# A change to a kernel

A Trainium2 kernel in raw Bass. Each change is traced through the code before it is run; then its result is given, and at the end why.

## The inputs

From the reference program:

~~~python
kernel_name = 'mk_gnn_resnorm_d2_gnn_r8_44e15b'
~~~

The reference program's inputs, by name, type and shape:

~~~text
x: float32 [6250, 128]
src: int32 [100000]
dst: int32 [100000]
edge_type_8: int32 [100000]
L0_gnn_bases: float32 [3, 4, 128, 128]
L0_gnn_comp: float32 [3, 8, 4]
L0_gnn_root: float32 [3, 128, 128]
L0_gnn_bias: float32 [3, 128]
L0_gnn_bn_weight: float32 [2, 128]
L0_gnn_bn_bias: float32 [2, 128]
L1_gnn_W_in: float32 [128, 64]
L1_gnn_b_in: float32 [64]
L1_gnn_W_out: float32 [64, 128]
L1_gnn_b_out: float32 [128]
~~~

## The kernel

This version passes the check below. Parts that the changes do not touch are left out, as marked.

~~~python
from contextlib import ExitStack
import numpy as np
import concourse.bass as bass
from concourse import mybir
ALU = mybir.AluOpType
ACT = mybir.ActivationFunctionType
F32 = mybir.dt.float32
F16 = mybir.dt.float16
BF16 = mybir.dt.bfloat16
I32 = mybir.dt.int32
N, E, D, H = 6250, 100000, 128, 64
R, BASES, LAYERS, HOPS = 8, 4, 3, 3
EPS = 1e-5
BW = 512
NB = -(-N // BW)
NP = NB * BW
NBLK = -(-N // 128)
# ... lines 18 to 21 left out
CH = 4
HI = BW // 128
NODST = 1048576.0
PER = 7
# ... lines 26 to 37 left out
DG = 8
# ... lines 39 to 41 left out
SH = SU // 2
# ... lines 43 to 49 left out
LIST_TILES = -(-(E + EP * DUMMIES) // 128)
# ... lines 51 to 61 left out
NCELL = NB * NBLK
PERIOD = 16
NF = (LIST_TILES - 1) // PERIOD
CELLS_UP = 128 * -(-NCELL // 128)
CK = CELLS_UP // 128
NM = LIST_TILES + NCELL - 1
NMP = 4 * -(-NM // 4)
MT = -(-NM // 128)
MW = (512, 512, NMP - 1024)
# ... lines 71 to 90 stand in the diff
def build(nc, x, src, dst, etype, bases, comp, root, bias, bn_w, bn_b, w_in, b_in, w_out, b_out, out):
    with ExitStack() as ctx:
        def sb(name, shape, dt=F32):
            return ctx.enter_context(nc.sbuf_tensor(name, shape, dt))
# ... lines 95 to 103 left out
        counts_dram = dram("counts", (128, NSLOT * BW), F16)
# ... lines 105 to 111 left out
        visit_src = sb("visit_src", [128, NVP], I32)
        visit_tile = sb("visit_tile", [128, VB], I32)
        visit_pack = sb("visit_pack", [1, NVW], I32)
        edge_area = sb("edge_area", [128, 6 * EC])
        unsorted = sb("unsorted", [1, 1], I32)
        next_dst = sb("next_dst", [EP, 2], I32)
# ... lines 118 to 126 left out
        iota = sb("iota", [128, BW])
# ... lines 128 to 132 left out
        iota16 = sb("iota16", [128, BW], F16)
# ... lines 134 to 139 left out
        zeros16 = sb("zeros16", [128, BW], F16)
        eps = sb("eps", [128, 1])
        stage_addr = sb("stage_addr", [EP, SU], I32)
# ... lines 143 to 145 left out
        tile_last_i = sb("tile_last_i", [EP, PER, 2], I32)
# ... lines 147 to 151 left out
        carry16 = sb("carry16", [128, 256], F16)
        cell_f = sb("cell_f", [128, 6, 2 * CK])
        cell_i = sb("cell_i", [128, 2, 2 * CK], I32)
        first_key = sb("first_key", [128, 3, LT])
# ... lines 156 to 162 stand in the diff
        moments = sb("moments", [128, 2])
        affine = sb("affine", [128, 4])
        node_stats = sb("node_stats", [128, 2, HI, 6])
        node_moments = sb("node_moments", [128, NBLK, 2])
        deviation = sb("deviation", [128, NBLK])
        def part(buf, at, cols, rows=EP, dt=F32):
            v = buf[0:rows, at:at + cols]
            return v if dt is F32 else v.bitcast(dt)
# ... lines 171 to 176 left out
        key_address = part(edge_area, SORT, CHUNKS, dt=I32)
        sorted_keys = part(edge_area, 4 * EC, SORT)
        assert SORT + CHUNKS <= 2 * EC
        src_i = part(bufD, 0, EC, dt=I32)
        dst_i = part(bufD, EC, EC, dt=I32)
        type_i = part(bufD, 2 * EC, EC, dt=I32)
        bucket_i = part(bufD, 3 * EC, EC, dt=I32)
        block_i = part(bufD, 4 * EC, EC, dt=I32)
# ... lines 185 to 187 left out
        group_i = part(bufD, 3 * EC, EC, dt=I32)
        low_i = part(bufD, 4 * EC, EC, dt=I32)
# ... lines 190 to 192 left out
        same = part(cur, 0, EC)
# ... lines 194 to 201 left out
        AT = 6 * EC
# ... lines 203 to 208 left out
        dst_rel = bufD[:, 0:NMP]
        src_rel = bufD[:, NMP:2 * NMP]
# ... lines 211 to 222 left out
        AT = 64 * CK
# ... lines 224 to 230 left out
        seg_row, forced_row, flag_row = (bufE[0:1, j * SEG:(j + 1) * SEG] for j in range(3))
        cell_row, tile_row, last_row = (cur[0:1, AT + j * 1536:AT + j * 1536 + n] for j, n in enumerate((SEG, 1536, SEG)))
        assert AT + 3 * 1536 <= NP and AT + LT * 128 <= 2752
        store_at = edge_area[0:1, 2 * EC:2 * EC + NMP].bitcast(I32)
        tile_keys = bufE[:, 0:MT * 128]
        tile_dst = bufE[:, MT * 128:2 * MT * 128]
        dst_hot = bufE[:, 0:DR * 64].bitcast(F16).rearrange("p (r n) -> p r n", r=DR)
        AT = DR * 64
        src_hot = bufE[:, AT:AT + SR * 256].bitcast(F16).rearrange("p (r n) -> p r n", r=SR)
        AT += SR * 256
        kept = bufE[:, AT:AT + KR * 256].bitcast(F16).rearrange("p (r n) -> p r n", r=KR)
# ... lines 242 to 256 left out
        psum = ctx.enter_context(nc.psum_tensor("psum", [128, 8, 512], F32))
        edges_in, params_in, rows_in, bases_in = sem("edges_in"), sem("params_in"), sem("rows_in"), sem("bases_in")
        constants = sem("constants")
        dve_step = sem("dve_step")
        empty_set, empty_out = sem("empty_set"), sem("empty_out")
# ... lines 262 to 279 left out
        src_hot_ready = sem("src_hot_ready")
        block_summed, block_carried, block_kept = sem("block_summed"), sem("block_carried"), sem("block_kept")
        block_stored = [sem(f"block_stored{r}") for r in range(KR)]
# ... lines 283 to 298 left out
        extras_made, extras_folded, sums_clear = sem("extras_made"), sem("extras_folded"), sem("sums_clear")
# ... lines 300 to 311 left out
        chunk = [slice(c * BW, (c + 1) * BW) for c in range(NB)]
        live = [slice(c * BW, min((c + 1) * BW, N)) for c in range(NB)]
        NXT = -(-NBLK // 4)
# ... lines 315 to 332 stand in the diff
            return BW if w < NB - 1 else LASTW
        def visits(k, v=0):
            return NV * k + v
# ... lines 336 to 346 left out
        def pair_column(pack, q):
            by = 6 * (q % 4) - 7
            return ((pack << -by) if by < 0 else (pack >> by)) & (COLS - 128)
# ... lines 350 to 358 left out
        def _(sp):
            sp.dma_start(bases_sb[:, :, :], bases[0].rearrange("b i o -> i b o")).then_inc(bases_in, 16)
            sp.dma_start(comp_sb[:, :], comp.rearrange("(a l) r b -> a (l r b)", a=1).to_broadcast([128, LAYERS * R * BASES])).then_inc(bases_in, 16)
# ... lines 362 to 369 left out
            sp.dma_start(rows[:, 0:full, :], x[0:full * 128, :].rearrange("(b p) d -> p b d", p=128)).then_inc(rows_in, 16)
            sp.dma_start(rows[0:LAST, full, :], x[full * 128:N, :]).then_inc(rows_in, 16)
            sp.wait_ge(empty_set, 4)
# ... lines 373 to 378 stand in the diff
            for layer in range(LAYERS - 1):
                sp.dma_start(bn_sb[:, 0, layer:layer + 1], bn_w[layer].rearrange("(o a) -> o a", a=1)).then_inc(params_in, 16)
                sp.dma_start(bn_sb[:, 1, layer:layer + 1], bn_b[layer].rearrange("(o a) -> o a", a=1)).then_inc(params_in, 16)
            for half in range(2):
                here = slice(half * H, (half + 1) * H)
                sp.dma_start(w_in_sb[:, here], w_in).then_inc(params_in, 16)
                sp.dma_start(w_out_sb[here, :], w_out).then_inc(params_in, 16)
                sp.dma_start(b_in_sb[here, :], b_in.rearrange("(p a) -> p a", a=1)).then_inc(params_in, 16)
# ... lines 387 to 394 left out
                                 table_stage[:, n % 4, :]).then_inc(table_out[n % 4], 16)
            def store_blocks(k):
                last = blocks_built(k + 1)
# ... lines 398 to 407 stand in the diff
            sp.wait_ge(keys_written, 16 * CHUNKS)
            sp.wait_ge(x_turned, NXT)
            sp.dma_start(list_rows, key_list[0:LIST_ROWS, :].rearrange("(j p n) w -> p j (n w)", j=LT, p=128)).then_inc(list_in, 16)
            for layer in range(1, LAYERS):
                if layer == 1:
                    sp.wait_ge(weights_ready, layer)
                    sp.dma_start(bases_sb[:, :, :], bases[layer].rearrange("b i o -> i b o")).then_inc(bases_in, 16)
# ... lines 415 to 420 stand in the diff
                store_blocks(layer)
            sp.wait_ge(deg_done, 1)
            sp.dma_start(inv_sqrt_dram.rearrange("(b n) -> b n", b=NBLK), deg_out).then_inc(deg_out_s, 16)
            sp.wait_ge(scale_clear, 1)
            for r in range(KR):
                sp.wait_ge(block_stored[r], 16 * len(range(r, NM, KR)))
            sp.wait_ge(deg_out_s, 16)
            def load_scale():
                sp.dma_start(bufE[0:H, 0:NROW], inv_sqrt_dram.rearrange("(a n) -> a n", a=1).to_broadcast([H, NROW])).then_inc(scale_in, 16)
            load_scale()
            sp.wait_ge(ln_back, NB)
            for hop in range(HOPS):
                for w in range(NB):
# ... lines 434 to 436 left out
                    for g in range(HG):
# ... lines 438 to 440 left out
                        at = (NBLK * w + HB * g) * BW
                        sp.dma_start(counts_in[:, n % RING, :, 0:cols],
# ... lines 443 to 449 stand in the diff
            for m in range(NXT):
                sp.wait_ge(ln_rows, NB + m + 1)
# ... lines 452 to 460 left out
        def _(pool):
# ... lines 462 to 466 left out
            g.memset(ones[:, :], 1.0).then_inc(constants, 1)
            g.memset(ones16[:, :], 1.0).then_inc(constants, 1)
            g.memset(ident[:, :], 0.0).then_inc(constants, 1)
            g.memset(ident16[:, :], 0.0).then_inc(constants, 1)
            g.memset(zeros16[:, :], 0.0).then_inc(constants, 1)
            g.memset(eps[:, :], EPS).then_inc(constants, 1)
            g.memset(mean_w[:, :], 1.0 / D).then_inc(constants, 1)
            g.iota(iota[:, :], [[1, BW]], base=0, channel_multiplier=0, allow_small_or_imprecise_dtypes=True).then_inc(constants, 1)
            g.iota(iota16[:, :], [[1, BW]], base=0, channel_multiplier=0, allow_small_or_imprecise_dtypes=True).then_inc(constants, 1)
            g.memset(carry16[:, :], 0.0).then_inc(constants, 1)
            g.iota(iota_rows[:, :], [[128, VB]], base=0, channel_multiplier=1, allow_small_or_imprecise_dtypes=True).then_inc(constants, 1)
            g.iota(iota_visit[:, :], [[1, NVP]], base=0, channel_multiplier=0, allow_small_or_imprecise_dtypes=True).then_inc(constants, 1)
            pool.wait_ge(constants, 12)
            for m in (ident, ident16, carry16[:, 128:256]):
                g.affine_select(out=m[:, 0:128], in_=m[:, 0:128], compare_op=ALU.not_equal, fill=1.0, base=0,
                                pattern=[[-1, 128]], channel_multiplier=1).then_inc(constants, 1)
            g.affine_select(out=earlier[:, :], in_=ones[:, :], compare_op=ALU.is_gt, fill=0.0, base=0,
                            pattern=[[1, 128]], channel_multiplier=-1).then_inc(constants, 1)
            g.memset(norm[:, :], 0.0).then_inc(constants, 1)
# ... lines 486 to 489 left out
            def place_dst(n):
                def turn(i, peeled=False):
                    for h in range(2):
                        if not peeled:
                            pool.wait_ge(written_dst[h], 16 * SH * i + 16 * SH * NSI * n)
                        here = slice(h * SH, (h + 1) * SH)
                        g.tensor_copy(stage_addr[:, here], address[:, bass.ds(SU * i + h * SH, SH)]).then_inc(placing, 1)
                        g.tensor_copy(stage_pay[:, here, :], payload[:, bass.ds(SU * i + h * SH, SH), :]).then_inc(placing, 1)
# ... lines 498 to 505 left out
            def visit(k):
                if k == 0:
                    pool.wait_ge(visits_ready, 1)
                for v in range(NV):
# ... lines 510 to 512 left out
                    g.indirect_dma_start(out=msg[:, n % MV, :], out_offset=None, in_=msg_table,
                                         in_offset=bass.IndirectOffsetOnAxis(ap=visit_src[:, v:v + 1], axis=0)).then_inc(visit_in[n % MV], 16)
            def load_tiles():
                pool.wait_ge(tiles_planned, 1)
                for j in range(MT):
                    g.indirect_dma_start(out=tile_keys[:, 128 * j:128 * j + 128], out_offset=None,
                                         in_=key_list[0:LIST_ROWS, :].rearrange("(t n) w -> t (n w)", n=128 // PAD),
                                         in_offset=bass.IndirectOffsetOnAxis(ap=tile_of[:, j:j + 1], axis=0)).then_inc(rows_of_tiles_in, 16)
            pool.wait_ge(empty_out, EMPTY_OUT)
# ... lines 522 to 535 left out
            for j in range(VB):
                g.indirect_dma_start(out=runs[:, j, :, :].rearrange("p e w -> p (e w)"), out_offset=None,
                                     in_=visit_rows.rearrange("(t e) w -> t (e w)", e=128),
                                     in_offset=bass.IndirectOffsetOnAxis(ap=visit_tile[:, j:j + 1], axis=0)).then_inc(tiles_in, 16)
# ... lines 540 to 546 left out
        def _(act):
            a = nc.scalar
            def build(k):
                first, last = blocks_built(k), blocks_built(k + 1)
                for m in range(first, last):
                    act.wait_ge(block_carried, m + 1)
                    if m >= KR:
                        act.wait_ge(block_stored[m % KR], 16 * (m // KR))
                    a.copy(kept[:, m % KR, :], psum[:, 4 + m % 3, :]).then_inc(block_kept, 1)
# ... lines 556 to 569 left out
            act.wait_ge(constants, CONSTANTS)
# ... lines 571 to 574 left out
            act.wait_ge(empty_out, EMPTY_OUT)
# ... lines 576 to 594 left out
            def deviations(n, c):
                act.wait_ge(ln_var, NB * n + c + 1)
                bl = blocks_of[c]
                here = slice(bl[0], bl[-1] + 1)
                a.activation(deviation[:, here], node_moments[:, here, 1], ACT.Sqrt, bias=eps[:, 0:1]).then_inc(ln_std, 1)
            act.wait_ge(deg_out_s, 16)
            for c in range(NB + 3):
                if c < NB:
                    deviations(0, c)
                if 2 <= c < NB + 2:
                    act.wait_ge(ln_back, c - 1)
                    at, w = (c - 2) * BW, len(blocks_of[c - 2]) * 128
                    a.copy(xT[:, at:at + w], psum[:, 4 + c % 2, 0:w]).then_inc(ln_out, 1)
                if c >= 3:
                    at = c - 3
                    act.wait_ge(proj_mm, at + 1)
                    a.activation(cur[0:H, chunk[at]], psum[0:H, 6 + at % 2, :], ACT.Identity, bias=b_in_sb[0:H, 0:1]).then_inc(proj_kept, 1)
                    a.activation(bufD[H:2 * H, chunk[at]], psum[H:2 * H, 6 + at % 2, :], ACT.Identity, bias=b_in_sb[H:2 * H, 0:1]).then_inc(first_kept, 1)
            for hop in range(HOPS):
                for m in range(HG):
                    n = HG * hop + m
                    here = slice(m * HB, m * HB + HB)
# ... lines 617 to 619 left out
                    a.copy(parts[:, here, 0:H], psum[:, 4 + m % 4, 0:HB * H].rearrange("p (b n) -> p b n", n=H)).then_inc(hop_kept, 1)
                    act.wait_ge(rest_ready, n + 1)
                    a.copy(parts[:, here, H:2 * H], rest.rearrange("p (b n) -> p b n", n=H)).then_inc(hop_low, 1)
# ... lines 623 to 628 left out
        def _(pe):
            t = nc.tensor
            pe.wait_ge(constants, CONSTANTS)
# ... lines 632 to 648 left out
            def sum_ranks():
                pe.wait_ge(plan_ready, 1)
                with pe.If(pe.value_load(unsorted[0:1, 0:1], min_val=0, max_val=1)):
                    for number, buckets in ((1, 128), (2, NBLK)):
                        pe.wait_ge(rank_counted, number)
# ... lines 654 to 682 left out
            def turn_tops():
                pe.wait_ge(tops_ready, 1)
                t.matmul(psum[0:NF, 6, 0:1], tops[0:1, :], ones[0:1, 0:1], start=True, stop=True).then_inc(tops_turned, 1)
# ... lines 686 to 735 left out
            def table_blocks(layer, source, first, last_block):
                for nb in range(first, last_block):
# ... lines 738 to 755 left out
                    t.matmul(psum[:, c % 6, :], root_sb[:, layer, :], source[:, chunk[c]], start=True, stop=True).then_inc(root_mm, 1)
            def degree(block, low, **flags):
                return t.matmul(psum[0:NBLK, 7, 0:128], block, low, skip_group_check=True, **flags)
# ... lines 759 to 781 stand in the diff
                    if c >= len(banks):
                        pe.wait_ge(visit_added, pairs(k, pairs_of(c - len(banks))[-1] + 1))
                    for v in chunk_of(c):
                        n = visits(k, v)
                        at = v % CH // 2 * W2
                        pe.wait_ge(visit_ready, n + 1)
                        pe.wait_ge(visit_in[n % MV], visit_loads(k, v))
                        t.matmul(psum[:, banks[c % len(banks)], at:at + W2], msg[:, n % MV, :], visit_sel[:, n % SV, :],
# ... lines 790 to 795 left out
                    if batch is not None:
# ... lines 797 to 805 left out
            def turn_group(hop, m):
                pe.wait_ge(hop_scaled, NB * hop + group_end(m))
                if m >= 4:
                    pe.wait_ge(parts_ready, HG * hop + m - 3)
# ... lines 810 to 813 left out
            def hop_sums(hop):
                flat = parts.rearrange("p b n -> p (b n)")
                for w in range(NB):
                    at, cols = NB * hop + w, cols_of(w)
                    if w == EXTRA_END + 2 and hop < HOPS - 1:
                        for m in range(4):
                            turn_group(hop + 1, m)
                    if at >= 2:
                        pe.wait_ge(sums_folded, at - 1)
                    for g in range(HG):
                        n = chunk_number(hop, w, g)
                        if w == 0:
                            pe.wait_ge(parts_ready, HG * hop + g + 1)
                        pe.wait_ge(counts_read[n % RING], 16 * (n // RING + 1))
                        for j in range(HB):
                            b = HB * g + j
                            for i in range(3):
                                s = 3 * b + i
                                half = slice(s % 2 * H, s % 2 * H + H)
                                last = t.matmul(psum[half, at % 2, 0:cols], parts[:, b, i * H:(i + 1) * H], counts_in[:, n % RING, j, 0:cols],
                                                start=s < 2, stop=s >= 3 * NBLK - 2)
                        last.then_inc(counts_used, 1)
                        if w == 0 and g + 4 < HG:
# ... lines 837 to 843 stand in the diff
                            column = pe.value_load(extra_at[0:1, 0, e:e + 1], min_val=0, max_val=(NBLK - 1) * PARTS)
                            bank = 4 + 2 * (x % 2)
                            t.matmul(psum[:, bank, :], flat[:, bass.ds(column, 2 * H)], extra_in[:, x % XR, :], start=True, stop=True)
                            t.matmul(psum[:, bank + 1, :], flat[:, bass.ds(column + H, 2 * H)], extra_in[:, x % XR, :],
# ... lines 848 to 890 left out
            degree(zeros16[0:EP, 0:NBLK], zeros16[0:EP, 0:128], start=False, stop=True).then_inc(degrees, 1)
# ... lines 892 to 913 left out
        def _(dve):
            v = nc.vector
            steps = [0]
            def link(ins):
                steps[0] += 1
                ins.then_inc(dve_step, 1)
                dve.wait_ge(dve_step, steps[0])
            def make_weights(layer):
# ... lines 922 to 924 left out
                for b in range(BASES):
                    for r in range(R):
                        at = (layer * R + r) * BASES + b
# ... lines 928 to 941 left out
            dve.wait_ge(constants, CONSTANTS)
            count, groups, totals, upto, starts, offsets, steps_of, left = (small[:, j, :] for j in range(8))
# ... lines 944 to 989 left out
            def find_addresses():
# ... lines 991 to 1006 left out
                v.tensor_tensor(key_address, found, iota[0:EP, 0:CHUNKS], ALU.add).then_inc(places_ready, 1)
# ... lines 1008 to 1011 left out
            def find_lasts():
                shape = [EP, NBLK, PER]
                block = tile_last_i[:, :, 0]
                upto = in_bucket[:, 0:NBLK * PER].rearrange("p (n j) -> p n j", j=PER)
# ... lines 1016 to 1020 left out
            def plan_visits():
                nb = NBLK - 1
                row, column = cuts_f[:, 0, 0:nb], cuts_f[0:nb, 1, 0:1]
                link(v.scalar_tensor_tensor(out=column, in0=psum[0:nb, 7, 128:129], scalar=1.0, in1=iota_rows[0:nb, 0:1], op0=ALU.add, op1=ALU.add))
                link(v.tensor_scalar(reached, iota_visit[0:nb, :], column, None, ALU.is_ge))
                v.scalar_tensor_tensor(out=row, in0=psum[:, 7, 64:64 + nb], scalar=1.0, in1=iota[:, 0:nb], op0=ALU.add, op1=ALU.add).then_inc(blocks_ready, 1)
# ... lines 1027 to 1031 left out
                v.tensor_scalar(visit_tile[:, :], tile_f, float(NETP - 1), None, ALU.min).then_inc(visits_planned, 1)
# ... lines 1033 to 1046 left out
            def find_slots(step, buckets, counts, starts, number):
# ... lines 1048 to 1050 left out
                dve.wait_ge(rank_summed, number)
# ... lines 1052 to 1162 left out
            def find_norms():
                missing = shares[:, 1, :, :]
                dve.wait_ge(shares_summed, 1)
                link(v.tensor_tensor(missing, psum[0:EP, 7, 0:2 * R].rearrange("p (j t) -> p j t", j=2), missing, ALU.subtract))
# ... lines 1167 to 1171 left out
            def split_sources():
                link(v.tensor_scalar(group_i, low_i, 7, None, ALU.logical_shift_right))
# ... lines 1174 to 1182 left out
            number, window, first_of, cell_key, tops_below, tiles_below = (cell_f[:, j, :] for j in range(6))
# ... lines 1184 to 1186 left out
            least_i = first_key[:, 1, :].bitcast(I32)
            firsts = psum[:, 4:6, :].rearrange("p b n -> p (b n)")
            cell_of, window_of, forced, extra_window, extra_block = (extra_f[0:NF, j, :] for j in range(5))
# ... lines 1190 to 1198 stand in the diff
                    link(v.tensor_scalar(iota_m[:, BW * k:BW * k + BW], iota[:, :], float(BW * k), None, ALU.add))
                link(v.tensor_copy(number[:, 0:CK], iota_rows[:, 0:CK]))
                link(v.tensor_scalar(number[:, CK:2 * CK], iota_rows[:, 0:CK], -1.0, 0.0, ALU.add, ALU.max))
                link(v.tensor_scalar(window, number, 1338.0, None, ALU.mult))
                link(v.tensor_copy(whole, window))
                link(v.tensor_scalar(shifted, whole, 16, None, ALU.logical_shift_right))
                link(v.tensor_copy(window, shifted))
                link(v.scalar_tensor_tensor(out=first_of, in0=window, scalar=-float(NBLK), in1=number, op0=ALU.mult, op1=ALU.add))
                link(v.scalar_tensor_tensor(out=cell_key, in0=window, scalar=float(CELL_STEP), in1=first_of, op0=ALU.mult, op1=ALU.add))
                link(v.tensor_scalar(first_of, first_of, 0.0, None, ALU.is_equal))
                dve.wait_ge(list_in, 16)
                link(v.tensor_reduce(least, list_rows, mybir.AxisListType.X, ALU.min))
                link(v.tensor_scalar(least_i, least.bitcast(I32), 16, 1023, ALU.logical_shift_right, ALU.bitwise_and))
                link(v.tensor_copy(first_cell, least_i))
                wide = [128, LT, 128]
                v.tensor_tensor(spread_keys, ident[:, :].unsqueeze(1).to_broadcast(wide), first_cell.unsqueeze(2).to_broadcast(wide), ALU.mult).then_inc(firsts_ready, 1)
            def find_cuts():
                dve.wait_ge(firsts_spread, 1)
                v.tensor_copy(tops[:, :], firsts[:, PERIOD:PERIOD * NF + 1:PERIOD]).then_inc(tops_ready, 1)
# ... lines 1218 to 1220 left out
                for k in range(2 * CK):
                    link(v.tensor_scalar(at_most[:, 0:NF], tops[:, :], cell_key[:, k:k + 1], 0.0, ALU.is_lt, ALU.add, accum_out=tops_below[:, k:k + 1]))
                link(v.tensor_scalar(cut, cut, -1.0, 0.0, ALU.add, ALU.max))
                link(v.tensor_tensor(cut, cut, number[:, 0:CK], ALU.add))
                link(v.tensor_tensor(extra_steps, tops_below[:, CK:2 * CK], tops_below[:, 0:CK], ALU.subtract))
            def find_reach():
# ... lines 1227 to 1248 left out
                v.tensor_scalar(tall[:, 0:CK, :], first_of[:, 0:CK].unsqueeze(2).to_broadcast(wide), float(jump - 128), 128.0, ALU.mult, ALU.add).then_inc(reach_ready, 1)
            def keep_dst_row():
                dve.wait_ge(rows_spread, 1)
                dve.wait_ge(rows_out, 16)
                for i, w in enumerate(MW):
                    link(v.tensor_scalar(dst_rel[:, BW * i:BW * i + w], psum[:, 4 + i, 0:w], -float(jump), None, ALU.add))
                link(v.memset(seg_row, 0.0))
                v.tensor_copy(tall[:, 0:CK, 0], extra_steps).then_inc(rows_taken, 1)
                dve.wait_ge(rows_taken, 1)
            def keep_row(row, number):
                dve.wait_ge(rows_spread, number)
# ... lines 1260 to 1262 left out
                dve.wait_ge(rows_taken, number)
            def find_tiles():
                dve.wait_ge(rows_spread, 4)
                for i, w in enumerate(MW):
                    link(v.tensor_scalar(flag_row[:, BW * i:BW * i + w], psum[0:1, 4 + i, 0:w], 0.0, None, ALU.is_gt))
                link(v.tensor_tensor(cell_row[:, m], seg_row[:, m], forced_row[:, m], ALU.subtract))
                link(v.memset(tile_row, 0.0))
                link(v.scalar_tensor_tensor(out=tile_row[:, m], in0=iota_m[0:1, m], scalar=1.0, in1=cell_row[:, m], op0=ALU.add, op1=ALU.subtract))
                v.tensor_scalar(tile_row[:, m], tile_row[:, m], float(LIST_TILES - 1), None, ALU.min).then_inc(row_ready, 1)
                dve.wait_ge(row_ready, 1)
            def find_slots_of_blocks():
# ... lines 1274 to 1285 stand in the diff
                link(v.memset(seg_row, 0.0))
                link(v.tensor_scalar(seg_row[:, 1:NM], last_row[:, 0:NM - 1], 0.0, None, ALU.is_equal))
                by_round = seg_row.rearrange("p (n j) -> p n j", j=ROUND)
                packed = flag_row[:, 0:NPK]
                link(v.tensor_copy(packed, by_round[:, :, ROUND - 1]))
                for j in range(ROUND - 2, -1, -1):
# ... lines 1292 to 1298 stand in the diff
                link(v.memset(cur[:, N:NP], 0.0))
            def plan_step(c):
                if c == PLAN[0]:
# ... lines 1302 to 1308 left out
                elif c == PLAN[4]:
                    keep_row(seg_row, 2)
                elif c == PLAN[5]:
                    link(v.memset(forced_row, 0.0))
                    keep_row(forced_row, 3)
# ... lines 1314 to 1319 left out
            def keep_rows_of_tiles():
                dve.wait_ge(rows_of_tiles_in, 16 * MT)
                keys, of_dst = tile_keys.bitcast(I32), tile_dst.bitcast(I32)
                link(v.tensor_scalar(of_dst, keys, LOW_BITS, (1 << DST_BITS + 4) - 1, ALU.logical_shift_right, ALU.bitwise_and))
# ... lines 1324 to 1327 left out
                for i, w in enumerate(MW):
                    here = slice(BW * i, BW * i + w)
                    link(v.tensor_tensor(dst_rel[:, here], psum[:, i, 0:w], dst_rel[:, here], ALU.subtract))
                    link(v.tensor_copy(src_rel[:, here], psum[:, 3 + i, 0:w]))
                v.tensor_scalar(dst_rel, dst_rel, 30000.0, None, ALU.min).then_inc(build_ready, 1)
                dve.wait_ge(build_ready, 1)
            def keep_visits():
# ... lines 1335 to 1348 left out
                for h, (lo, hi) in enumerate(((0, BW), (BW, NVP))):
                    last = v.tensor_copy(norm[:, lo:hi], psum[:, 4 + h, 0:hi - lo])
# ... lines 1351 to 1359 left out
            def visit(k):
# ... lines 1361 to 1365 left out
                def select(c):
                    for at in chunk_of(c):
                        n, q = visits(k, at), at // 2
                        if n >= SV:
                            dve.wait_ge(visit_summed, n - SV + 1)
                        to, low = visit_sel[:, n % SV, :], visit_dst[:, at:at + 1]
                        v.tensor_scalar(to, iota[:, 0:W2], low, norm[:, at:at + 1], ALU.is_equal, ALU.mult).then_inc(visit_ready, 1)
                def spread_sources(c):
# ... lines 1374 to 1381 stand in the diff
                        return
                    if batch >= 2:
                        dve.wait_ge(degrees, batch - 1)
                    u, here = degree_hot[:, batch % 2, :, :], slice(DG * batch, DG * batch + DG)
                    for to, high, n in ((u[:, :, 0:NBLK], src_block, NBLK), (u[:, :, NBLK + 1:NBLK + 129], src_low, 128)):
                        last = v.tensor_tensor(to, high[:, here].unsqueeze(2).to_broadcast([EP, DG, n]),
                                               iota16[0:EP, 0:n].unsqueeze(1).to_broadcast([EP, DG, n]), ALU.is_equal)
                    last.then_inc(degree_ready, 1)
                def add(c, pack):
                    banks = BANKS
                    dve.wait_ge(visit_summed, visits(k, chunk_of(c)[-1]) + 1)
                    for q in pairs_of(c):
                        column, at = pair_column(pack, q), q % 2 * W2
                        if pairs(k, q):
                            dve.wait_ge(visit_added, pairs(k, q))
                        to = agg_and[:, bass.ds(column, W2)]
                        v.tensor_tensor(to, to, psum[:, banks[c % len(banks)], at:at + W2], ALU.add).then_inc(visit_added, 1)
                lag = LAG
                for c in range(NQ + lag):
# ... lines 1401 to 1404 left out
                    if c >= lag:
                        at = c - lag
                        if at % 2 == 0:
                            pack = dve.value_load(visit_pack[0:1, at // 2:at // 2 + 1], min_val=0, max_val=64 ** 4 - 1)
                        add(at, pack)
# ... lines 1410 to 1412 left out
            def split_group(hop, m):
                n = HG * hop + m
                here = slice(m * HB, m * HB + HB)
# ... lines 1416 to 1419 left out
                v.tensor_tensor(rest_of, psum[:, 4 + m % 4, 0:HB * H].rearrange("p (b n) -> p b n", n=H), parts[:, here, 0:H], ALU.subtract).then_inc(rest_ready, 1)
                dve.wait_ge(hop_low, n + 1)
                v.tensor_tensor(parts[:, here, 2 * H:3 * H], rest_of, parts[:, here, H:2 * H], ALU.subtract).then_inc(parts_ready, 1)
# ... lines 1423 to 1426 left out
            def fold_extras(hop, w, to):
                for g in range(HG):
# ... lines 1429 to 1435 stand in the diff
                    dve.wait_ge(sums_folded, NB * hop + w)
                    bank = 4 + 2 * (x % 2)
                    fold(to[:, bass.ds(column, BW)], (psum[H:2 * H, bank + 1, :], psum[H:2 * H, bank, :], psum[0:H, bank, :]), extras_folded)
# ... lines 1439 to 1445 stand in the diff
                dve.wait_ge(sums_folded, NB * hop + w + 1)
                for c in range(0 if w == EXTRA_END else w, w + 1):
                    v.tensor_tensor(scaled[:, chunk[c]], of[:, chunk[c]], scale[:, chunk[c]], ALU.mult).then_inc(hop_scaled, 1)
            def normalise(n, other):
# ... lines 1450 to 1462 left out
                def scale_rows(c):
                    dve.wait_ge(ln_std, base + c + 1)
                    bl = blocks_of[c]
                    here = deviation[:, bl[0]:bl[-1] + 1]
                    link(v.reciprocal(here, here))
# ... lines 1468 to 1481 left out
            for layer in range(LAYERS):
# ... lines 1483 to 1497 left out
                v.tensor_tensor(affine[:, 3:4], bn_sb[:, 1, layer:layer + 1], affine[:, 0:1], ALU.subtract).then_inc(affine_ready, 1)
# ... lines 1499 to 1556 left out
~~~

## The check

Each version is built for the chip and then run in the instruction-level simulator with its race detector on. The run must end, and the outputs must be finite and agree with the reference within bounds. A version can fail by a data race, a semaphore race, a deadlock, NaN or inf, wrong values, a read of memory that it has not written, or a refusal by the build. The simulator fills memory that was never written with NaN and refuses most reads of bytes that still belong to an earlier tile. The race detector takes semaphore waits and drains, with what follows from them, as order. Queue order serves between TensorE's matmuls and transposes, except in the row-tile case below; on another engine it does not order a compute instruction's write after an earlier compute instruction's read, whatever the distance. It also counts as data races, when nothing orders them, two engines on one PSUM bank and 32-partition quadrant, reads included; two matmuls from different row tiles of one tiling mode into one bank and quadrant; and two Pool instructions in which different Q7 cores both read or both write the same 16 partitions, the cores being counted from each operand's start partition. A wait on an engine's compute instruction covers its earlier compute instructions. Most reads of SBUF or PSUM bytes last written under another tensor's name are refused, padding included.

## Change 1, to the kernel above

~~~diff
--- before.py
+++ after.py
@@ -71,20 +71,23 @@
 ROUND = 16
 NPK = -(-NM // ROUND)
 SEG = NPK * ROUND
-NSLOT = NCELL + NF + 4
-TRASH = NCELL + NF
+NX = NF + 1
+HALF = -(-NM // 2)
+NSLOT = NCELL + NX + 4
+TRASH = NCELL + NX
 DR = 12
 SR = 12
 KR = 4
-STORES = 8
+STORES = 16
 HB = 7
 HG = NBLK // HB
 RING = 4
 XR = 4
 PARTS = 3 * H
 LASTW = 128
-EXTRA_END = -(-NF // HG)
+EXTRA_END = -(-NX // HG)
 assert N - (NB - 1) * BW <= LASTW and NBLK == HB * HG and EXTRA_END + 2 < NB and NMP <= 1536
+assert HALF % 2 == 0 and NMP == 2 * HALF
 assert LAYERS * NQ // 6 >= EC // DG and NV % 2 == 0 and NVP <= 128 * VB
 assert EC + DUMMIES <= SORT and N <= NO_DST and BW == 1 << LOW_BITS and NBLK < CELL_STEP
 assert R == 1 << TYPE_BITS and N <= 1 << GROUP_BITS and EC % SU == 0 and NBLK <= 64
@@ -156,7 +159,9 @@
         tops = sb("tops", [128, NF])
         extra_f = sb("extra_f", [128, 8, 1])
         extra_i = sb("extra_i", [128, 2, 1], I32)
-        extra_at = sb("extra_at", [1, 2, NF], I32)
+        extra_at = sb("extra_at", [1, 2, NX], I32)
+        split_f = sb("split_f", [1, 4])
+        split_i = sb("split_i", [1, 2], I32)
         tile_of = sb("tile_of", [128, MT], I32)
         carry_pack = sb("carry_pack", [1, NPK], I32)
         stats = sb("stats", [128, NB, 6])
@@ -315,18 +320,20 @@
         CONSTANTS = 17
         EMPTY_PER = (128 * NETP - E) // 32
         assert 32 * EMPTY_PER == 128 * NETP - E
-        EMPTY_OUT = 32
+        EMPTY_OUT = 48
         PARAMS = 8 + LAYERS + 2 * (LAYERS - 1)
         blocks_of = [range(4 * m, min(4 * m + 4, NBLK)) for m in range(NXT)]
         def blocks_built(k, c=0):
             return NM * (NQ * (k - 1) + c) // (2 * NQ)
         def built(k, c):
             return range(blocks_built(k, c), blocks_built(k, c + 1)) if k else range(0)
+        def place_of(m):
+            return HALF * (m % 2) + m // 2
         def chunk_number(hop, w, g=0):
             return (NB * hop + w) * HG + g
         def extra_of(w, g):
             n = HG * (w - 1) + g
-            return n if 0 <= n < NF else None
+            return n if 0 <= n < NX else None
         def group_end(m):
             return min((m + 1) * HB * 128 - 1, NP - 1) // BW + 1
         def cols_of(w):
@@ -373,6 +380,8 @@
             sp.dma_start(visit_rows[E:128 * NETP, :].rearrange("(p n) w -> p (n w)", p=32),
                          staging[0:32, 0:3 * EMPTY_PER]).then_inc(empty_out, 16)
             sp.dma_start(key_list[0:LIST_ROWS, :].rearrange("(p n) w -> p (n w)", p=128), no_keys).then_inc(empty_out, 16)
+            sp.wait_ge(constants, 12)
+            sp.dma_start(counts_dram[:, (NCELL + NF) * BW:(NCELL + NX) * BW], zeros16[:, :]).then_inc(empty_out, 16)
             sp.dma_start(root_sb[:, :, :], root.rearrange("l i o -> i l o")).then_inc(params_in, 16)
             for layer in range(LAYERS):
                 sp.dma_start(bias_sb[:, layer:layer + 1], bias[layer].rearrange("(o a) -> o a", a=1)).then_inc(params_in, 16)
@@ -398,10 +407,14 @@
                 for m in range(blocks_built(k), last):
                     if m % STORES == 0 or m == blocks_built(k):
                         upto = min(m - m % STORES + STORES, last)
-                        addresses = nc.values_load_multi_w_load_instructions(
-                            store_at[0:1, m:upto], engines=(mybir.EngineType.SP,))[1]
-                        begin = m
-                    at = addresses[m - begin]
+                        addresses = {}
+                        for first in (m, m + 1):
+                            here = range(first, upto, 2)
+                            if here:
+                                lo = place_of(first)
+                                addresses.update(zip(here, nc.values_load_multi_w_load_instructions(
+                                    store_at[0:1, lo:lo + len(here)], engines=(mybir.EngineType.SP,))[1]))
+                    at = addresses[m]
                     sp.wait_ge(block_kept, m + 1)
                     sp.dma_start(counts_dram[:, bass.ds(at, BW)], kept[:, m % KR, :]).then_inc(block_stored[m % KR], 16)
             table(0)
@@ -415,6 +428,7 @@
                 table(layer)
                 if layer == 1:
                     sp.wait_ge(tiles_planned, 1)
+                    sp.wait_ge(empty_out, EMPTY_OUT)
                 if layer + 1 < LAYERS:
                     sp.wait_ge(weights_ready, layer + 1)
                     sp.dma_start(bases_sb[:, :, :], bases[layer + 1].rearrange("b i o -> i b o")).then_inc(bases_in, 16)
@@ -443,7 +457,7 @@
                                      counts_dram[:, at:at + HB * BW].rearrange("p (b n) -> p b n", n=BW)[:, :, 0:cols]).then_inc(counts_read[n % RING], 16)
                         e = extra_of(w, g)
                         if e is not None:
-                            number = NF * hop + e
+                            number = NX * hop + e
                             if number >= XR:
                                 sp.wait_ge(extras_used, number - XR + 1)
                             sp.dma_start(extra_in[:, number % XR, :], counts_dram[:, (NCELL + e) * BW:(NCELL + e + 1) * BW]).then_inc(extra_read[number % XR], 16)
@@ -759,23 +773,22 @@
             def visit(k):
                 pe.wait_ge(root_kept, NB * (k + 1))
                 banks = BANKS
-                carry = [None]
+                carry = [None, None]
                 def count_block(m):
+                    stream, at = m % 2, place_of(m)
                     pe.wait_ge(src_hot_ready, m + 1)
-                    if m >= 3:
-                        pe.wait_ge(block_kept, m - 2)
                     t.matmul(psum[:, 4 + m % 3, :], dst_hot[:, m % DR, :], src_hot[:, m % SR, :],
                              start=True, stop=False).then_inc(block_summed, 1)
-                    if m % ROUND == 0 or carry[0] is None:
-                        carry[0] = pe.value_load(carry_pack[0:1, m // ROUND:m // ROUND + 1], min_val=0, max_val=2 ** ROUND - 1)
-                    if m == 0:
-                        last = t.matmul(psum[:, 4, :], carry16[:, 0:128], zeros16[:, :], start=False, stop=True)
+                    if at % ROUND == 0 or carry[stream] is None:
+                        carry[stream] = pe.value_load(carry_pack[0:1, at // ROUND:at // ROUND + 1], min_val=0, max_val=2 ** ROUND - 1)
+                    if m < 2:
+                        last = t.matmul(psum[:, 4 + m % 3, :], carry16[:, 0:128], zeros16[:, :], start=False, stop=True)
                     else:
-                        by = 7 - m % ROUND
-                        column = ((carry[0] << by) if by >= 0 else (carry[0] >> -by)) & 128
+                        by = 7 - at % ROUND
+                        column = ((carry[stream] << by) if by >= 0 else (carry[stream] >> -by)) & 128
                         pe.compute_val(column * 2)
-                        pe.wait_ge(block_kept, m)
-                        last = t.matmul(psum[:, 4 + m % 3, :], carry16[:, bass.ds(column, 128)], kept[:, (m - 1) % KR, :], start=False, stop=True)
+                        pe.wait_ge(block_kept, m - 1)
+                        last = t.matmul(psum[:, 4 + m % 3, :], carry16[:, bass.ds(column, 128)], kept[:, (m - 2) % KR, :], start=False, stop=True)
                     last.then_inc(block_carried, 1)
                 def sums(c):
                     blocks = list(built(k, c))
@@ -837,7 +850,7 @@
                             turn_group(hop, g + 4)
                         e = extra_of(w, g)
                         if e is not None:
-                            x = NF * hop + e
+                            x = NX * hop + e
                             pe.wait_ge(extra_read[x % XR], 16 * (x // XR + 1))
                             if x >= 2:
                                 pe.wait_ge(extras_folded, x - 1)
@@ -1190,9 +1203,9 @@
             top_i, part_i = extra_i[0:NF, 0, :], extra_i[0:NF, 1, :]
             jump = (1 << DST_BITS) - 128 * (NBLK - 1)
             m = slice(0, NMP)
-            by_four = [1, NMP // 4, 4]
-            trash = iota[0:1, 0:4].unsqueeze(1).to_broadcast(by_four)
-            slot = forced_row[:, m].rearrange("p (n j) -> p n j", j=4)
+            by_two = [1, HALF // 2, 2]
+            trash = [iota[0:1, 2 * j:2 * j + 2].unsqueeze(1).to_broadcast(by_two) for j in range(2)]
+            slot = [forced_row[:, HALF * j:HALF * j + HALF].rearrange("p (n j) -> p n j", j=2) for j in range(2)]
             def find_firsts():
                 dve.wait_ge(x_turned, NXT)
                 for k in range(3):
@@ -1274,12 +1287,29 @@
                 link(v.memset(last_row, 0.0))
                 link(v.tensor_tensor(last_row[:, 0:NM - 1], seg_row[:, 0:NM - 1], seg_row[:, 1:NM], ALU.is_lt))
                 link(v.memset(last_row[:, NM - 1:NM], 1.0))
+                link(v.memset(last_row[:, HALF - 1:HALF], 1.0))
                 link(v.tensor_tensor(forced_row[:, m], forced_row[:, m], cell_row[:, m], ALU.subtract))
                 link(v.scalar_tensor_tensor(out=forced_row[:, m], in0=forced_row[:, m], scalar=float(NCELL), in1=flag_row[:, m], op0=ALU.add, op1=ALU.mult))
                 link(v.tensor_tensor(forced_row[:, m], forced_row[:, m], cell_row[:, m], ALU.add))
-                link(v.scalar_tensor_tensor(out=slot, in0=slot, scalar=-float(TRASH + 1), in1=trash, op0=ALU.add, op1=ALU.subtract))
+                after, rest_of_piece = slice(HALF, NM), flag_row[:, HALF:NM]
+                link(v.tensor_scalar(rest_of_piece, seg_row[:, after], seg_row[:, HALF - 1:HALF], None, ALU.is_equal))
+                link(v.scalar_tensor_tensor(out=rest_of_piece, in0=forced_row[:, after], scalar=-float(NCELL + NX), in1=rest_of_piece,
+                                            op0=ALU.add, op1=ALU.mult))
+                link(v.tensor_tensor(forced_row[:, after], forced_row[:, after], rest_of_piece, ALU.subtract))
+                cell, product, split_window, split_block = (split_f[:, j:j + 1] for j in range(4))
+                link(v.tensor_scalar(cell, cell_row[:, HALF - 1:HALF], -1.0, None, ALU.add))
+                link(v.tensor_scalar(product, cell, 1338.0, None, ALU.mult))
+                link(v.tensor_copy(split_i[:, 0:1], product))
+                link(v.tensor_scalar(split_i[:, 1:2], split_i[:, 0:1], 16, None, ALU.logical_shift_right))
+                link(v.tensor_copy(split_window, split_i[:, 1:2]))
+                link(v.scalar_tensor_tensor(out=split_block, in0=split_window, scalar=-float(NBLK), in1=cell, op0=ALU.mult, op1=ALU.add))
+                link(v.tensor_scalar(extra_at[:, 0, NF:NX], split_block, float(PARTS), None, ALU.mult))
+                link(v.tensor_scalar(extra_at[:, 1, NF:NX], split_window, float(BW), None, ALU.mult))
+                for j in range(2):
+                    link(v.scalar_tensor_tensor(out=slot[j], in0=slot[j], scalar=-float(TRASH + 1), in1=trash[j], op0=ALU.add, op1=ALU.subtract))
                 link(v.tensor_tensor(forced_row[:, m], forced_row[:, m], last_row[:, m], ALU.mult))
-                link(v.scalar_tensor_tensor(out=slot, in0=slot, scalar=float(TRASH), in1=trash, op0=ALU.add, op1=ALU.add))
+                for j in range(2):
+                    link(v.scalar_tensor_tensor(out=slot[j], in0=slot[j], scalar=float(TRASH), in1=trash[j], op0=ALU.add, op1=ALU.add))
                 dve.wait_ge(rows_out, 16)
                 link(v.tensor_scalar(store_at, forced_row[:, m], float(BW), None, ALU.mult))
             def pack_carries():
@@ -1292,7 +1322,7 @@
                     link(v.scalar_tensor_tensor(out=packed, in0=packed, scalar=2.0, in1=by_round[:, :, j], op0=ALU.mult, op1=ALU.add))
                 link(v.tensor_copy(carry_pack[:, :], packed))
                 dve.wait_ge(tiles_spread, 1)
-                link(v.tensor_copy(extra_at[:, :, :].rearrange("p a n -> p (a n)"), psum[0:1, 5, 0:2 * NF]))
+                link(v.tensor_copy(extra_at[:, :, 0:NF], psum[0:1, 5, 0:2 * NF].rearrange("p (a n) -> p a n", a=2)))
                 v.tensor_copy(tile_of[:, :], psum[:, 4, 0:MT]).then_inc(tiles_planned, 1)
                 dve.wait_ge(tiles_planned, 1)
                 dve.wait_ge(x_kept, NXT)
@@ -1374,8 +1404,9 @@
                     for m in built(k, c):
                         if m >= SR:
                             dve.wait_ge(block_summed, m - SR + 1)
-                        v.tensor_scalar(dst_hot[:, m % DR, :], iota16[:, 0:128], dst_rel[:, m:m + 1], None, ALU.is_equal)
-                        v.tensor_scalar(src_hot[:, m % SR, :], iota16[:, :], src_rel[:, m:m + 1], None, ALU.is_equal).then_inc(src_hot_ready, 1)
+                        at = place_of(m)
+                        v.tensor_scalar(dst_hot[:, m % DR, :], iota16[:, 0:128], dst_rel[:, at:at + 1], None, ALU.is_equal)
+                        v.tensor_scalar(src_hot[:, m % SR, :], iota16[:, :], src_rel[:, at:at + 1], None, ALU.is_equal).then_inc(src_hot_ready, 1)
                 def count_degrees(c):
                     batch = degree_batch(k, c)
                     if batch is None:
@@ -1429,7 +1460,7 @@
                     e = extra_of(w, g)
                     if e is None:
                         continue
-                    x = NF * hop + e
+                    x = NX * hop + e
                     column = dve.value_load(extra_at[0:1, 1, e:e + 1], min_val=0, max_val=(NB - 1) * BW)
                     dve.wait_ge(extras_used, x + 1)
                     dve.wait_ge(extras_folded, x)
@@ -1439,7 +1470,7 @@
             def fold_sums(hop, w, to):
                 at, cols = NB * hop + w, cols_of(w)
                 dve.wait_ge(counts_used, chunk_number(hop, w, HG))
-                dve.wait_ge(extras_folded, NF * hop + min(NF, HG * w))
+                dve.wait_ge(extras_folded, NX * hop + min(NX, HG * w))
                 here = slice(BW * w, BW * w + cols)
                 fold(to[:, here], (psum[H:2 * H, at % 2, 0:cols], psum[0:H, at % 2, 0:cols]), sums_folded)
             def scale_next(hop, w, of):
~~~

### Trace

**1. Inventory of the diff.**
- Constants: `NX = NF + 1`, `HALF`; `NSLOT`, `TRASH`, `EXTRA_END` follow `NX`; `STORES` goes 8→16; new assert.
- SBUF: `extra_at` widens to NX; `split_f` and `split_i` are new.
- `EMPTY_OUT` 32→48; `place_of`; `extra_of` limit.
- SP: a wait on `constants`, a zero-fill DMA into `counts_dram`, address loads in two groups, a wait on `empty_out`, `NX*hop`.
- PE: `count_block` runs two interleaved streams, carry comes from `m-2`, and one `block_kept` wait is removed.
- DVE: trash pattern by half, a forced end at HALF-1, slot for the rest of the split piece, `extra_at` tail, `place_of` columns, NX counts.

**2. Place mapping.** The assert `NMP == 2 * HALF` with HALF even allows NM%4 of 0 or 3. DUMMIES and EP are left out, so the assert cannot be evaluated. Take NM=2·HALF-1: even m give places 0..HALF-1 and odd m give HALF..2·HALF-2 = NM-1. For even NM both halves have HALF places. Every place is visited once, and each stream is in ascending order. DVE uses `dst_rel[:, at:at+1]` with the same `place_of`.

**3. PSUM banks 4..6.** Removed: `if m >= 3: pe.wait_ge(block_kept, m - 2)`. Can block m's first matmul hit a bank that ACT still reads? Block m reuses the bank of m-3, so it needs `block_kept >= m-2`. Block m-1 waited for `block_kept >= (m-1)-1 = m-2`. For m=3, block 2 waits for 1, so block 0 is kept. For m=4, block 3 waits for 2. For m=700, block 699 waits for 698, which covers block 697. Blocks 0, 1 and 2 use fresh banks 4, 5, 6. Earlier DVE reads there (`psum[:, 3 + i, 0:w]`) precede `src_hot_ready` on DVE through linked steps. ACT's earlier users stand in left-out lines, behind `pe.wait_ge(root_kept, NB * (k + 1))` at the visit's start.

**4. Ring `kept`, four slots.** PE block m reads `kept[:, (m - 2) % KR, :]` after `block_kept >= m-1`, so m-2 is written. ACT overwrites that slot with block m+2 after `block_carried >= m+3`, which includes block m's carry matmul. The store of m-2 is covered by `block_stored`: m=6 waits for slot 2 at 16, the store of block 2. Could the new depth stall? PE asks for less than before (m-1 instead of m), and ACT asks for the same, so there is no cycle.

**5. Carry bits.** `seg_row[:, 1:NM]` is 1 where the preceding place is not last. The new `last_row[:, HALF - 1:HALF]` = 1 makes the bit at HALF zero. Packing ends with bit j for place 16q+j. With at%16=3, the shift is 4, which puts bit 3 at bit 7. With at%16=12, `>> 5` puts bit 12 at bit 7. Stream 1 at m=3 has place HALF+1 and `carry[1]` None or held. At m=1, at=HALF: it is loaded from word HALF//16. It reloads whenever its own place is a multiple of 16. For m<2 the matmul uses zeros, bank `4 + m % 3`, correct for both. A mid-list start of layer 2 reloads both streams, since both are None.

**6. Slots.** `forced_row` is one-based: cell number, or NCELL+forced. For the split piece, `rest_of_piece` = (forced-(NCELL+NX))·equal; subtracting gives NCELL+NX where equal. The trash pair gives (s-TRASH-1-t)·last+TRASH+t, thus s-1 = NCELL+NF for the last place, or TRASH+t. That slot is in range: NSLOT = NCELL+NX+4. `flag_row` is overwritten only after its last use as flag. The in-place operands have identical patterns, the scalar `seg_row[:, HALF - 1:HALF]` is [1,1] on partition 0, and each step is linked.

**7. Trash collisions.** Do two stores land in one trash slot unordered? m=0,1,2,3 give places 0, HALF, 1, HALF+1, so t=0,2,1,3; m=4 gives 0 again. Store m+4 follows `block_kept` of m+4, which follows `block_stored` of m's store. The four slots repeat with exactly the period of the ring, and HALF even fits `by_two`.

**8. Extra slot when the cut falls on a boundary.** Then no second-half place equals the segment and nobody stores NCELL+NF. The zero-fill DMA covers it: `zeros16` [128,512] F16 into BW columns. Source: the Pool memset is fifth of exactly twelve printed increments; Pool itself waits for 12 before the next five, and 12+5 = CONSTANTS = 17, so no other increment can fill it. Destination order: the fill may be overwritten by a layer-1 store; SP first passes `sp.wait_ge(empty_out, EMPTY_OUT)`. Total 3·16=48, and Pool and ACT wait for the same name. The Trainium skill's DMA page says that only the full increment shows data landed; all three DMAs are counted in full here. Pool makes constants before it waits for `empty_out`, so that wait closes no cycle; lines 462-466 are left out.

**9. Location of the split piece.** cell = cell_row[HALF-1]-1, 0..636. 636·1338=850968, >>16 = 12; 49·1338=65562 gives 1; 48 gives 0. The largest drift, 636·0.53/65536≈0.005, stays under 1/49. block·192 and window·512 match the units of the `value_load` maxima. The later copy writes only `extra_at[:, :, 0:NF]` with shape [1,2,NF] on both sides, so column NF survives. All four `split_f` and both `split_i` columns are written before they are read.

**10. Store addresses.** At m=0, upto=16: even group lo=0, 8 values; odd group lo=HALF, 8 values; the dict is keyed by m. With a single block left the odd range is empty and skipped. An odd start m=709: upto=720, groups 709,711.. (6) and 710,712.. (5), each consecutive in place. Sixteen registers may be live on SP instead of eight. The register limit is not stated by the Trainium skill, so this is a residual risk.

**11. Hops.** SP, PE and DVE all number extras `NX * hop + e`, with waits `x-1`, `x+1`, and `fold_sums` expects NX·hop+min(NX,7w). At w=EXTRA_END the minimum is NX. Extra windows can be ahead of or behind w already, since forced cells at tile 16(n+1) advance faster than n/7, so `fold` must accumulate; its body is left out. Scaling of chunks 0..w occurs at w==EXTRA_END, after that count. PE turns groups at EXTRA_END+2, when group_end(3)=7 chunks are scaled if EXTRA_END≥6. NF is near 48 to 55, giving EXTRA_END 7 or 8. It cannot be stuck.

**12. Space.** New bytes per partition are about 32 before padding; the total cannot be formed.

**13. Weighing.** No fault was followed to a failure. The riskiest access is the PE write of bank `4 + m % 3` without its own wait, closed by `pe.wait_ge(block_kept, m - 1)` in the preceding block; next is the twice-written extra slot, closed by SP's wait for 48. What remains open is the new assert's arithmetic and register use on SP and PE. The forecast is that the version should pass.

Verdict before the run: it passes the check (chance of passing: 83 in 100).

### Result

The version passed the check. It also gave the right result on a Trainium2 chip.

## Why change 1 passed

A near version failed with a data race:

~~~text
RaceCondition: Single-core race (core 0)
WRITE(counts) without proper synchronization with prior op WRITE(counts) that updates block_stored1 to 16, but this WRITE only waited on block_stored1 >= 0. Both are SDMA packets (numbered per (queue, engine) ring, over the whole run, in the order their producers registered them): prior is packets on HWDGE queue of SP (qSPDynamicHW) engines 0,1,2,3,4,5,6,7,8,9,10,11,12,13,14,15 (#130 on engine 0); current is packets on HWDGE queue of SP (qSPDynamicHW) engines 0,1,2,3,4,5,6,7,8,9,10,11,12,13,14,15 (#133 on engine 0): same ring (engine 0), but no packet from #130 up to (not including) #133 carri [cut]
[cut]
~~~

From that version to this one:

~~~diff
--- before.py
+++ after.py
@@ -88,5 +88,5 @@
 EXTRA_END = -(-NX // HG)
 assert N - (NB - 1) * BW <= LASTW and NBLK == HB * HG and EXTRA_END + 2 < NB and NMP <= 1536
-assert HALF % 4 == 2
+assert HALF % 2 == 0 and NMP == 2 * HALF
 assert LAYERS * NQ // 6 >= EC // DG and NV % 2 == 0 and NVP <= 128 * VB
 assert EC + DUMMIES <= SORT and N <= NO_DST and BW == 1 << LOW_BITS and NBLK < CELL_STEP
@@ -1204,7 +1204,7 @@
             jump = (1 << DST_BITS) - 128 * (NBLK - 1)
             m = slice(0, NMP)
-            by_four = [1, NMP // 4, 4]
-            trash = iota[0:1, 0:4].unsqueeze(1).to_broadcast(by_four)
-            slot = forced_row[:, m].rearrange("p (n j) -> p n j", j=4)
+            by_two = [1, HALF // 2, 2]
+            trash = [iota[0:1, 2 * j:2 * j + 2].unsqueeze(1).to_broadcast(by_two) for j in range(2)]
+            slot = [forced_row[:, HALF * j:HALF * j + HALF].rearrange("p (n j) -> p n j", j=2) for j in range(2)]
             def find_firsts():
                 dve.wait_ge(x_turned, NXT)
@@ -1306,7 +1306,9 @@
                 link(v.tensor_scalar(extra_at[:, 0, NF:NX], split_block, float(PARTS), None, ALU.mult))
                 link(v.tensor_scalar(extra_at[:, 1, NF:NX], split_window, float(BW), None, ALU.mult))
-                link(v.scalar_tensor_tensor(out=slot, in0=slot, scalar=-float(TRASH + 1), in1=trash, op0=ALU.add, op1=ALU.subtract))
+                for j in range(2):
+                    link(v.scalar_tensor_tensor(out=slot[j], in0=slot[j], scalar=-float(TRASH + 1), in1=trash[j], op0=ALU.add, op1=ALU.subtract))
                 link(v.tensor_tensor(forced_row[:, m], forced_row[:, m], last_row[:, m], ALU.mult))
-                link(v.scalar_tensor_tensor(out=slot, in0=slot, scalar=float(TRASH), in1=trash, op0=ALU.add, op1=ALU.add))
+                for j in range(2):
+                    link(v.scalar_tensor_tensor(out=slot[j], in0=slot[j], scalar=float(TRASH), in1=trash[j], op0=ALU.add, op1=ALU.add))
                 dve.wait_ge(rows_out, 16)
                 link(v.tensor_scalar(store_at, forced_row[:, m], float(BW), None, ALU.mult))
~~~

The easiest place to break was the trash slots. With `place_of`, blocks are stored in an order that alternates between the two halves, while a place that is not last in its segment goes to a trash slot.

Within one layer's block stores, the only order between stores to one trash slot comes from the `kept` ring. ACT waits `act.wait_ge(block_stored[m % KR], 16 * (m // KR))` before `kept` is rewritten, and SP waits `block_kept, m + 1`. So store m+4 follows store m, and shorter distances are unordered.

The near version numbered trash by place modulo 4 across the whole row, under `assert HALF % 4 == 2`. Blocks 0 to 4 have places 0, HALF, 1, HALF+1, 2, hence trash 0, 2, 1, 3, 2. Block 4 can meet block 1, three stores apart. The message fits: the prior write raised `block_stored1` to 16, which is block 1, the current write had waited only for `block_stored1 >= 0`, and packets #130 and #133 are three apart. The pair 1 and 4 is therefore likely; the message names no block.

Here `trash` and `slot` are built per half with `by_two`: places in the first half take 0, 1 and those in the second take 2, 3. Blocks 0 to 4 get 0, 2, 1, 3, 0, and every repeat is four apart. The distance rule comes from the code's waits. The Trainium skill's DMA page adds that two DMAs on one queue are not ordered by it.

The trace in hindsight. The forecast was right. Step 7 decided it: it lists 0, 2, 1, 3, then 0 and ties the repeat to `block_stored`, which is exactly what the near version lacked. Step 13 did not rank this store among the riskiest accesses, though it had been closed. The run settles the open doubts on the new assert, the registers that SP and PE hold, and the space. Step 11 leaned on the left-out body of `fold` and a guessed range for NF, step 3 on left-out ACT lines, step 8 on left-out Pool lines; none of these showed up as a fault.

To carry over. When a change reorders which block is stored when, recompute which scratch slot each consecutive store uses, and check that any repeat is at least as far apart as the ring whose semaphores order the stores.
